# A change to a kernel

A Trainium2 kernel in raw Bass. Each change is traced through the code before it is run; then its result is given, and at the end why.

## The inputs

The reference program's inputs, by name, type and shape:

~~~text
x: float32 [1, 128, 256]
ctx_768: float32 [1, 12544, 192]
L0_xattn_Wq: float32 [256, 256]
L0_xattn_bq: float32 [256]
L0_xattn_Wk: float32 [192, 256]
L0_xattn_bk: float32 [256]
L0_xattn_Wv: float32 [192, 256]
L0_xattn_bv: float32 [256]
L0_xattn_W1: float32 [256, 512]
L0_xattn_b1: float32 [512]
L0_xattn_W2: float32 [512, 256]
L0_xattn_b2: float32 [256]
L0_attn_c_attn_w: float32 [256, 768]
L0_attn_c_attn_b: float32 [768]
L0_attn_c_proj_w: float32 [256, 256]
L0_attn_c_proj_b: float32 [256]
L0_ffn_Wg: float32 [256, 8]
L0_ffn_bg: float32 [8]
L0_ffn_W1: float32 [8, 256, 1024]
L0_ffn_b1: float32 [8, 1024]
L0_ffn_W2: float32 [8, 1024, 256]
L0_ffn_b2: float32 [8, 256]
L1_xattn_Wq: float32 [256, 1024]
L1_xattn_Wk: float32 [192, 1024]
L1_xattn_Wv: float32 [192, 1024]
L1_xattn_Wo: float32 [1024, 256]
L1_xattn_bo: float32 [256]
L1_attn_W: float32 [256, 256]
L1_ffn_router_kernel_DE: float32 [256, 8]
L1_ffn_kernel_gating_EDF: float32 [8, 256, 512]
L1_ffn_kernel_up_EDF: float32 [8, 256, 512]
L1_ffn_kernel_down_EFD: float32 [8, 512, 256]
~~~

## The kernel

This version passes the check below. Parts that the changes do not touch are left out, as marked.

~~~python
from contextlib import ExitStack
import numpy as np
import concourse.bass as bass
from concourse import mybir
F32 = mybir.dt.float32
F16 = mybir.dt.float16
ALU = mybir.AluOpType
ACT = mybir.ActivationFunctionType
AX = mybir.AxisListType
P = 128
EPS = 1e-5
H = 16
# ... lines 13 to 17 left out
        self.engine, self.sem, self.n = engine, sem, 0
# ... lines 19 to 24 left out
def by_rows(region, a, n):
    return region[:, 0:a * n].rearrange("p (a n) -> p a n", a=a)
def perceiver_kernel(nc, d, out):
    _, N_TOK, D = d["x"].shape
    _, M, C = d["ctx_768"].shape
    NE = d["L0_ffn_Wg"].shape[1]
    F0 = d["L0_ffn_W1"].shape[2]
    F1 = d["L1_ffn_kernel_gating_EDF"].shape[2]
    assert N_TOK == P and D == 2 * P and C == 192 and M % P == 0
# ... lines 34 to 37 left out
    CW = CH * C
# ... lines 39 to 43 left out
    NF, NF1 = F0 // P, F1 // P
    with ExitStack() as ctx:
        def sb(name, shape, dt):
            return ctx.enter_context(nc.sbuf_tensor(name, shape, dt))
        def sem(name):
            return ctx.enter_context(nc.semaphore(name))
        ctxT_a_hi = sb("ctxT_a_hi", [P, M], F16)
        ctxT_a_lo = sb("ctxT_a_lo", [P, M], F16)
        ctxT_b = sb("ctxT_b", [P, M], F16)
        q_all = sb("q_all", [P, 5, H * P], F16)
# ... lines 54 to 56 left out
        p16 = sb("p16", [P, 4, 8 * P], F16)
        p16_flat = p16[:, :, :].rearrange("p a b -> p (a b)")
        stage = sb("stage", [P, 4 * CW], F32)
        ctx16 = [stage[:, n * CW:(n + 1) * CW].bitcast(F16).rearrange("p (t c) -> p t c", t=CH)
                 for n in range(4)]
        tail = stage[:, 4096:4 * CW]
        bias2 = tail[0:8, 0:D]
        wg = tail[:, 256:272].rearrange("p (a n) -> p a n", a=2)
        bias_rows = tail[0:8, 272:272 + D]
        wv16 = sb("wv16", [P, 4, 1024], F16)
        v16 = sb("v16", [P, 2 * 8 * 130], F16)
# ... lines 68 to 70 left out
        x = sb("x_tok", [P, D], F32)
        xn = sb("xn", [P, D], F32)
        xnT = sb("xnT", [P, 2, P], F32)
        att = sb("att", [P, 1024], F32)
        ident = sb("ident", [P, P], F32)
        ident16 = sb("ident16", [P, P], F16)
# ... lines 77 to 88 left out
        def dram(name, shape, dt=F16):
# ... lines 90 to 92 left out
        ld_exp1 = [sem(f"ld_exp1_{e}") for e in range(NE)]
# ... lines 94 to 98 left out
        st_hi, st_low = ([sem(f"st_{part}{n}") for n in range(3)] for part in ("hi", "low"))
# ... lines 100 to 113 left out
        ln_var, ln_rstd, ln_xn, ln_turned, ln_made = (
            sem(n) for n in ("ln_var", "ln_rstd", "ln_xn", "ln_turned", "ln_made"))
# ... lines 116 to 120 left out
        keys_summed, keys_hi, keys_low = (sem(n) for n in ("keys_summed", "keys_hi", "keys_low"))
        values_summed, values_hi, values_hi_act, values_made = (
            sem(n) for n in ("values_summed", "values_hi", "values_hi_act", "values_made"))
        values0_summed, values0_out = sem("values0_summed"), sem("values0_out")
        sums_read = sem("sums_read")
        scored, exped, low_made, weighed, att_made = (
            sem(n) for n in ("scored", "exped", "low_made", "weighed", "att_made"))
        wo_turned, wo_in, att_parts = sem("wo_turned"), sem("wo_in"), sem("att_parts")
        low_placed = sem("low_placed")
        outT_made, outT_turned = sem("outT_made"), sem("outT_turned")
        tail_blank, cp_blank = sem("tail_blank"), sem("cp_blank")
        sa_centred, sa_exped, sa_turned, sa_copied = (
            sem(n) for n in ("sa_centred", "sa_exped", "sa_turned", "sa_copied"))
        sa_summed, sa_weighed, sa_scaled = (sem(n) for n in ("sa_summed", "sa_weighed", "sa_scaled"))
# ... lines 135 to 141 stand in the diff
        CL, row = {}, 0
        for name, n in (("L0_xattn_bq", 2), ("L0_xattn_bk", 2), ("L0_xattn_bv", 2), ("L0_xattn_b1", 4),
                        ("L0_attn_c_attn_b", 4), ("L0_ffn_b1", NE * F0 // P)):
            CL[name] = row
            row += n
        BR = {name: n for n, name in enumerate(("L0_xattn_b2", "L0_attn_c_attn_b", "L0_attn_c_proj_b",
                                                "L1_xattn_bo", "L0_ffn_bg"))}
        def col(name, i):
            return cols[:, CL[name] + i:CL[name] + i + 1]
        def row_select(name):
            return ident[0:8, BR[name]:BR[name] + 1].to_broadcast([8, P])
        class XA:
            pass
        L0, L1 = XA(), XA()
# ... lines 156 to 159 left out
        L0.running = W[:, 5568:9152].bitcast(F16).rearrange("p (h k) -> p h k", h=H // 2)
        L0.k_parts = [W[:, 9152 + 448 * n:9152 + 448 * (n + 1)].bitcast(F16) for n in range(6)]
        L0.copied = [p16_flat[:, n * CLEN:(n + 1) * CLEN] for n in range(3)]
# ... lines 163 to 165 left out
        L1.wq, L1.wk = stage[:, 0:2048], stage[:, 2048:4096]
        L1.wv, L1.wo = stage[:, 0:2048], stage[:, 2048:4096]
        L1.wv_low = wv16[:, 3, :], q_max[:, 0:1024]
        L1.wk16 = spare.rearrange("p (a n) -> p a n", a=4)
        L1.running = W[:, 8960:14336].bitcast(F16).rearrange("p (h k) -> p h k", h=H // 2)
        L1.k_parts = ([p16_flat[:, n * CLEN:(n + 1) * CLEN] for n in range(4)]
                      + [W[:, 14784 + 448 * n:14784 + 448 * (n + 1)].bitcast(F16) for n in range(2)])
        L1.copied = [r.bitcast(F16) for r in (att[:, 0:672], W[:, 7168:7840], W[:, 7840:8512])]
# ... lines 174 to 182 left out
        for L in (L0, L1):
            L.blocks = [(c, i) for g in range(L.ng) for c in range(NCH)
                        for i in range(g * (L.nI // L.ng), (g + 1) * (L.nI // L.ng))]
            L.place = {block: b for b, block in enumerate(L.blocks)}
# ... lines 187 to 205 left out
        shift_hi, shift_pair = small[:, 176:184].bitcast(F16), small[:, 144:176]
# ... lines 207 to 210 left out
        def turns_of0():
            turns = [("ab", 0, 0), ("lo", 0, 0), ("keys", 0, 0)]
            for c in range(NCH + 1):
                h = u = 0
                for kind in ORDER0:
# ... lines 216 to 218 left out
                    elif kind == "keys1" and c < NCH:
                        turns.append(("keys", 2 * c + 1, 0))
                    elif kind == "keys0" and c + 1 < NCH:
                        turns.append(("keys", 2 * (c + 1), 0))
                    elif kind in ("ab", "lo") and c + 1 < NCH:
                        turns.append((kind, c + 1, 0))
                    elif kind == "values" and c:
# ... lines 226 to 237 left out
        def pairs_of(L):
            pairs, before, last = [], [], {}
            for i, (kind, n, h) in enumerate(TURNS[L.n]):
# ... lines 241 to 293 left out
        KW0 = [r.bitcast(F16).rearrange("p (s k) -> p s k", s=8) for r in (stage[:, 0:3584], W[:, 1536:5120])]
        p_whole = [p16_flat.bitcast(F32), W[:, 5568:7616]]
# ... lines 296 to 302 left out
        KW1 = [[W[:, o:o + 3584].bitcast(F16).rearrange("p (h k) -> p h k", h=8) for o in (7168 * n, 7168 * n + 3584)]
# ... lines 304 to 312 left out
            o = (h % L1.per_bank) * L1.vw
            return ps[:, O1_BANK + h // L1.per_bank, o:o + L1.vw]
        def p_split(part, b, j):
            o = (2 * part + b) * 1024 + j * 512
            return p16_flat[:, o:o + 512]
        E0_STAGE = stage[:, 0:2048], stage[:, 2048:4096]
        E0_VALUES = W[:, 11200:13248], W[:, 13248:15296]
        E0_KEYS = W[:, 0:2048], W[:, 2048:4096]
        E0_PROBS = W[:, 4096:6144], p16_flat.bitcast(F32)
        EXPERT0 = 2 * (E0_STAGE, E0_VALUES, E0_KEYS, E0_PROBS)
        F1W = 2 * F1
        def raw1(e, n):
            if e < 6:
                return (ctxT_a_hi, ctxT_a_lo, ctxT_b)[n][:, 2 * F1W * e:2 * F1W * (e + 1)].bitcast(F32)
# ... lines 327 to 338 stand in the diff
        fuse_parts = [[scratch[:, o:o + 256].bitcast(F16).rearrange("p (f q) -> p f q", f=NF1)
                       for o in (2304 + 512 * n, 2560 + 512 * n)] for n in range(2)]
        wa, wr = by_rows(W[:, 14336:14848], 2, D), by_rows(W[:, 14848:14864], 2, NE)
        sa_attT = scratch[:, 0:2 * P].rearrange("p (a q) -> p a q", a=2)
        ff_hT = scratch[:, 256:256 + 4 * P].rearrange("p (a q) -> p a q", a=4)
        q_half = scratch[:, 0:512].rearrange("p (j a q) -> p j a q", j=2, a=2)
        kT = scratch[:, 512:768].rearrange("p (a q) -> p a q", a=2)
        sa_prob = scratch[:, 768:768 + 2048].rearrange("p (s q) -> p s q", s=H)
        sa_probT = scratch[:, 2816:2816 + 2048].rearrange("p (s q) -> p s q", s=H)
        v_tok = att[:, 512:512 + D + 16]
        per_sum, sa_out = scratch[:, 0:512], scratch[:, 512:1024]
        def sa_head(r, i):
            return 8 * (i // 2) + 2 * r + i % 2
        wT = scratch[0:8, 4480:4480 + P]
        WS = 32.0
        w2_parts = [[W[:, o:o + 1024].bitcast(F16).rearrange("p (f n) -> p f n", f=NF) for o in homes]
                    for homes in ((7616, 8640), (9664, 6144))]
        h_parts = [[t.rearrange("p (f q) -> p f q", f=NF) for t in homes]
                   for homes in ((v16[:, 0:1024], v16[:, 1024:2048]),
                                 (W[:, 10688:11200].bitcast(F16), att[:, 0:512].bitcast(F16)))]
        g_s = small[:, 224:232]
# ... lines 360 to 364 left out
        fuse = [scratch[:, 1024 * n:1024 * n + NF1 * P].rearrange("p (f q) -> p f q", f=NF1) for n in range(2)]
        sig = [scratch[:, 1024 * n + 512:1024 * n + 512 + NF1 * P] for n in range(2)]
        g_pr, g_w = small[:, 240:248], small[:, 248:256]
# ... lines 368 to 371 left out
        def sync(sp):
            def load_blocks(s, region, src):
                a, n = src.shape[0] // P, src.shape[1]
                sp.dma_start(by_rows(region, a, n), src.rearrange("(a p) n -> p a n", p=P)).then_inc(s, 16)
# ... lines 376 to 393 left out
            def wait_stores(L, c, g=0):
                for n, value in enumerate(part_stores(L, c, g)):
                    sp.wait_ge(st_hi[n], value)
                    sp.wait_ge(st_low[n], value)
            def load_keys0(c):
# ... lines 399 to 401 left out
                for r, part in enumerate((0, 1, 0)):
                    src = L0.dram[part][:, c * CLEN:(c + 1) * CLEN].rearrange("(s p) k -> p s k", p=32)
                    sp.dma_start(KW0[c % 2][32 * r:32 * (r + 1), :, :], src).then_inc(ld_keys[c % 2], 16)
            def store_values(c):
                for u, own in enumerate((slice(0, 4 * VT0), slice(4 * VT0, VROW))):
# ... lines 407 to 414 left out
            def load_keys1(n):
# ... lines 416 to 421 left out
                both, hi = KW1[n % 2]
                ks, rows = slice(c * CLEN, (c + 1) * CLEN), slice(g * 512, (g + 1) * 512)
                hi_rows = hi[0:64, :, :]
# ... lines 425 to 458 left out
            for name, lo, w in (("L0_xattn_b2", 0, D), ("L0_attn_c_attn_b", 2 * D, D), ("L0_attn_c_proj_b", 0, D),
                                ("L1_xattn_bo", 0, D), ("L0_ffn_bg", 0, NE)):
# ... lines 461 to 498 left out
            def load_part1(e, n):
                name = ("L1_ffn_kernel_gating_EDF", "L1_ffn_kernel_up_EDF", "L1_ffn_kernel_down_EFD")[n]
                load_blocks(ld_exp1[e], raw1(e, n), d[name][e])
            for b in range(L1.nB):
                store_keys(L1, b)
                if 0 <= b - EARLY < 24:
# ... lines 505 to 507 left out
                    both, hi = KW1[0]
                    dst = (both[0:64, h, :], both[64:P, h, :], hi[0:64, h, :])[part]
# ... lines 510 to 529 left out
        def gpsimd(pool):
            settle = Settle(pool, pool_own)
            def rsqrt_var(k):
                rstd = small[:, 8:9]
                pool.wait_ge(ln_var, k + 1)
                pool.tensor_tensor(rstd, rstd, minus_half[:, :], ALU.pow).then_inc(ln_rstd, 1)
            def split_weights16(w, dst, n, low=None):
                top, rest = w[:, 0:n], w[0:CB, n:2 * n]
                settle(pool.tensor_scalar(top, top, VS, None, ALU.mult))
                settle(pool.tensor_copy(dst[:, 0, :], top))
                settle(pool.tensor_tensor(dst[:, 1, :], top, dst[:, 0, :], ALU.subtract))
                settle(pool.tensor_scalar(rest, rest, VS, None, ALU.mult))
                settle(pool.tensor_copy(dst[0:CB, 2, :], rest))
                settle(pool.tensor_tensor(dst[0:CB, 3, :], rest, dst[0:CB, 2, :], ALU.subtract))
                ins = pool.tensor_copy(dst[CB:P, 2, :], rest)
                if low is not None:
                    ins = pool.tensor_copy(low, dst[0:CB, 3, :])
# ... lines 547 to 572 left out
            pool.tensor_scalar(bk_scaled, cols[:, bk:bk + 2], VS, None, ALU.mult).then_inc(bk_made, 1)
            pool.wait_ge(bk_made, 1)
            for g in range(2):
                pool.wait_ge(q_hi, g + 1)
                pool.tensor_tensor(q_two[:, g * 1024:(g + 1) * 1024].rearrange("p (h q) -> p h q", h=8),
                                   bc(q_rest[:, g, :], 1, [P, 8, P]), bc(head16[:, :], 2, [P, 8, P]),
                                   ALU.mult).then_inc(q_low, 1)
                pool.wait_ge(q_low, g + 1)
            hi, low, stack = (t.rearrange("p (g s n) -> p g s n", g=2, s=4) for t in (q_max, q_two, q_one))
            for i in range(4):
                rows = slice(32 * i, 32 * (i + 1))
                settle(pool.tensor_copy(stack[0:32, :, i, :], hi[rows, :, i, :]))
                settle(pool.tensor_copy(stack[32:64, :, i, :], hi[rows, :, i, :]))
                ins = pool.tensor_copy(stack[64:96, :, i, :], low[rows, :, i, :])
# ... lines 587 to 596 left out
            for c in range(POOL_SPLITS, NCH):
# ... lines 598 to 601 left out
                for t in range(CH):
                    ins = pool.tensor_tensor(ctx16[c % 4][:, t, C:2 * C], whole[:, t, :], ctx16[c % 4][:, t, 0:C],
                                             ALU.subtract)
# ... lines 605 to 625 left out
            hi, both = (t.rearrange("p (i j q) -> p i j q", i=8, j=2) for t in (q_max, q_one))
            for j in range(2):
                rows = slice(64 * j, 64 * (j + 1))
                settle(pool.tensor_copy(both[0:CB, :, j, :], hi[rows, :, j, :]))
                ins = pool.tensor_copy(both[CB:P, :, j, :], hi[rows, :, j, :])
                if j == 0:
                    settle(ins)
            ins.then_inc(q_placed, 1)
            pool.wait_ge(q_placed, 2)
            pool.wait_ge(ld_wv, WV_IN[1])
            settle(pool.memset(wv16[CB:P, 3, :].bitcast(F32), 0.0))
            settle(split_weights16(L1.wv, wv16[:, :, 0:1024], 1024))
            for n in range(2):
                pool.memset(v_tile(n)[:, :, L1.dh:L1.dh + 1], 1.0)
                ins = pool.memset(v_tile(n)[:, :, L1.dh + 1:L1.dh + 2], 0.0)
            ins.then_inc(wv_made, 1)
            pool.wait_ge(wv_made, 2)
            pool.wait_ge(max_scored, n_max(L1, NCH - 1, H // 2 - 1))
            settle(pool.memset(q_max[0:CB, 0:1024].bitcast(F32), 0.0))
            pool.tensor_copy(q_max[CB:P, 0:1024], wv16[0:CB, 3, :]).then_inc(low_placed, 1)
            pool.wait_ge(low_placed, 1)
# ... lines 647 to 653 stand in the diff
                    settle(pool.tensor_scalar(raw, raw, WS, None, ALU.mult))
                    settle(pool.tensor_copy(hi, raw))
                    pool.tensor_tensor(low, raw, hi, ALU.subtract).then_inc(w1_split, 1)
# ... lines 657 to 662 stand in the diff
            def turn_xn(k, bank):
                pe.wait_ge(ln_xn, k + 1)
                pe.transpose(ps[:, bank, 0:P], xn[:, 0:P], ident[:, :])
                pe.transpose(ps[:, bank, P:2 * P], xn[:, P:2 * P], ident[:, :]).then_inc(ln_turned, 1)
            def project_q(L):
                wq = by_rows(L.wq, 2, L.inner)
                pe.wait_ge(ld_w, PROJ_IN[L.n])
                pe.wait_ge(ln_made, 1 if L is L0 else 4)
                for i in range(L.nI):
                    o = ps[:, 7, i * P:(i + 1) * P] if L is L0 else ps[:, 6 + i // 4, i % 4 * P:(i % 4 + 1) * P]
                    for a in range(2):
                        ins = mm(o, wq[:, a, i * P:(i + 1) * P], xnT[:, a, :], a == 0, a == 1)
                    if L is L0 or i == L.nI - 1:
                        ins.then_inc(q_projected, 1)
            def turn_ab(c, slot):
                c16 = ctx16[c % 4]
                hi, b = (ps[:, 2 * slot + n, :].bitcast(F16) for n in range(2))
                pe.wait_ge(ctx_split, c + 1)
                for t in range(CH):
                    pe.transpose(hi[:, t * P:(t + 1) * P], c16[:, t, 0:P], ident16[:, :])
# ... lines 683 to 688 left out
            def turn_lo(c, slot):
                lo = ps[:, 2 * slot, :].bitcast(F16)
# ... lines 691 to 693 left out
            def project_keys(L, b, slot):
# ... lines 695 to 702 left out
                for n, (k0, k1) in enumerate(banks):
# ... lines 704 to 709 left out
                for n, (k0, k1) in enumerate(banks):
# ... lines 711 to 739 left out
            def first_pass(L):
                for i, (kind, n, h) in enumerate(TURNS[L.n]):
# ... lines 742 to 748 left out
                    elif kind == "lo":
                        turn_lo(n, slot)
                    elif kind == "keys":
# ... lines 752 to 755 left out
                    elif kind == "values":
                        values0(n, h, slot)
                    elif is_direct(L, h):
# ... lines 759 to 812 left out
            def score1(g, t, j):
# ... lines 814 to 821 left out
                both, hi = KW1[n % 2]
                for k in range(4):
# ... lines 824 to 827 left out
                    ins = mm(o, hi[:, hh, own], q_two[:, qs], False, True)
# ... lines 829 to 897 left out
            w1, w2 = wview(W1_OFF, 2, 512), wview(W2_OFF, 4, D)
# ... lines 899 to 902 left out
            mm(ps[:, 2, 0:D], row_select("L0_xattn_b2"), bias_rows, True, False)
            add_causal(1)
            pe.wait_ge(step_dve, D_HID)
            for f in range(4):
                ins = mm(ps[:, 2, 0:D], ff_hT[:, f, :], w2[:, f, :], False, f == 3)
# ... lines 908 to 911 left out
            ca = wview(CA_OFF, 2, 3 * D)
            mm(ps[:, 2, 0:D], row_select("L0_attn_c_attn_b"), bias_rows, True, False)
            pe.wait_ge(ln_made, 2)
            for bank, first in ((1, 0), (3, 2)):
                for n in range(2):
                    w = slice((first + n) * P, (first + n + 1) * P)
                    for a in range(2):
                        ins = mm(ps[:, bank, n * P:(n + 1) * P], ca[:, a, w], xnT[:, a, :], a == 0, a == 1)
                ins.then_inc(step_pe, 1)
            for a in range(2):
                ins = mm(ps[:, 2, 0:D], xnT[:, a, :], ca[:, a, 2 * D:3 * D], False, a == 1)
# ... lines 923 to 952 left out
            for r in range(4):
                pe.wait_ge(sa_scaled, r + 1)
                if r == 0:
                    mm(ps[:, 4, 0:D], row_select("L0_attn_c_proj_b"), bias_rows, True, False)
                ins = mm(ps[:, 4, 0:D], sa_out[:, r * P:(r + 1) * P], cp[:, r, :], False, r == 3)
# ... lines 958 to 960 left out
            pe.wait_ge(ln_made, 3)
            for a in range(2):
                ins = mm(ps[:, 1, 0:NE], xnT[:, a, :], wg[:, a, :], False, a == 1)
            ins.then_inc(gate_in, 1)
            def hidden0(e):
                b = e % 2
                w1 = by_rows(EXPERT0[e][0], 2, F0)
                pe.wait_ge(ld_exp0[e], 32)
                if e >= 2:
                    pe.wait_ge(hid_made, 2 * (e - 1))
                for k in range(NF // 4):
                    for j in range(4):
                        f = 4 * k + j
                        for a in range(2):
                            ins = mm(ps[:, 2 + 2 * b + k, j * P:(j + 1) * P], w1[:, a, f * P:(f + 1) * P], xnT[:, a, :],
                                     a == 0, a == 1)
                    ins.then_inc(hid_summed, 1)
            def down0(e):
                b = e % 2
                (hi, low), (w_hi, w_low) = h_parts[b], w2_parts[b]
                o = ps[:, 6 + b, 0:D]
# ... lines 982 to 984 left out
                for f in range(NF):
                    if f % 4 == 0:
                        pe.wait_ge(h_split, 2 * e + f // 4 + 1)
                    mm(o, hi[:, f, :], w_hi[:, f, :], f == 0, False)
                    mm(o, hi[:, f, :], w_low[:, f, :], False, False)
                    ins = mm(o, low[:, f, :], w_hi[:, f, :], False, f == NF - 1)
                ins.then_inc(exp_summed, 1)
            for e in range(NE + 1):
                if e < NE:
                    hidden0(e)
                if e == 0:
                    pe.wait_ge(gate_made, 1)
                    pe.transpose(ps[0:8, 0, 0:P], g_w, ident[:, :]).then_inc(step_pe, 1)
                if e == 1:
                    pe.wait_ge(step_act, A_WT)
                    mm(ps[:, 1, 0:D], wT, bias2, True, True).then_inc(step_pe, 1)
# ... lines 1001 to 1005 left out
            wo = by_rows(L1.wo, 8, D)
            pe.wait_ge(ld_w2, REST_IN[1])
            pe.wait_ge(wo_in, 1)
            mm(ps[:, 4, 0:D], row_select("L1_xattn_bo"), bias_rows, True, False)
            for a in range(4):
                mm(ps[:, 4, 0:D], attT1[:, a, :], wo[:, a, :], False, False)
            for n, parts in enumerate(((4,), (5, 6), (7,))):
# ... lines 1013 to 1018 left out
            for a in range(4, 8):
                if a in (4, 7):
                    pe.wait_ge(wo_in, 2 if a == 4 else 3)
                ins = mm(ps[:, 4, 0:D], attT1[:, a, :], wo[:, a, :], False, a == 7)
# ... lines 1023 to 1029 left out
            pe.wait_ge(ln_made, 5)
            for a in range(2):
                ins = mm(ps[:, 1, 0:P], xnT[:, a, :], xnT[:, a, :], a == 0, a == 1)
            ins.then_inc(step_pe, 1)
            pe.wait_ge(step_dve, D_MASK)
            pe.transpose(ps[:, 2, 0:P], mask, ident[:, :]).then_inc(step_pe, 1)
            pe.wait_ge(step_dve, D_KEPT)
            pe.transpose(ps[:, 5, 0:P], prob, ident[:, :]).then_inc(step_pe, 1)
            pe.wait_ge(step_act, A_MASKT)
            mm(ps[:, 6, 0:D], kept_maskT[:, P:2 * P], w_rows, True, True).then_inc(step_pe, 1)
            pe.wait_ge(step_act, A_KEPT)
            mm(ps[:, 3, 0:D], kept_maskT[:, 0:P], xn[:, :], True, True).then_inc(step_pe, 1)
            turn_xn(5, 0)
            pe.wait_ge(ln_made, 6)
            for a in range(2):
                ins = mm(ps[:, 1, 0:NE], xnT[:, a, :], wr[:, a, :], a == 0, a == 1)
# ... lines 1046 to 1072 stand in the diff
                o = ps[:, 6 + b, 0:D]
                pe.wait_ge(hid_made, 2 * NE + p + 1)
# ... lines 1075 to 1088 stand in the diff
                    hidden1(p)
                if p:
                    down1(p - 1)
        def scalar(act):
            def exp(out_, in_, scale=1.0):
                return act.activation(out_, in_, ACT.Exp, scale=scale)
            def copy_xnT(k, bank):
                act.wait_ge(ln_turned, k + 1)
                act.copy(xnT[:, :, :], ps[:, bank, 0:2 * P].rearrange("p (a b) -> p a b", a=2)).then_inc(ln_made, 1)
            def cast_chunk(c):
                act.wait_ge(ld_ctx[c % 3], 16 * (c // 3 + 1))
                if c >= 4:
                    act.wait_ge(lo_turned, c - 3)
                act.copy(ctx16[c % 4][:, :, 0:C],
# ... lines 1103 to 1136 left out
            def first_pass(L):
                for i, (kind, n, h) in enumerate(TURNS[L.n]):
                    if kind == "ab":
# ... lines 1140 to 1142 left out
                        act.copy(ctxT_a_hi[:, n * CLEN:(n + 1) * CLEN],
                                 ps[:, i % 4 * 2, :].bitcast(F16)[:, 0:CLEN]).then_inc(hi_out, 1)
                    elif kind == "keys":
# ... lines 1146 to 1150 left out
                    elif kind == "values":
                        values0_copy(n, h, PAIR[L.n][i])
                    elif kind == "max" and not is_direct(L, h):
# ... lines 1154 to 1167 left out
            def attend1():
                first_pass(L1)
                load_exp_table()
                for n, value in enumerate(part_stores(L1, NCH - 1, 1)):
# ... lines 1172 to 1206 left out
            act.copy(v_tok[:, 0:D], ps[:, 2, 0:D]).then_inc(step_act, 1)
# ... lines 1208 to 1216 left out
            def cast_w2(e):
# ... lines 1218 to 1220 left out
                act.activation(w2_parts[e % 2][0], by_rows(EXPERT0[e][1], NF, D), ACT.Copy, scale=WS).then_inc(w2_cast, 1)
# ... lines 1222 to 1225 left out
            def gelu0(e):
                b = e % 2
                for k in range(NF // 4):
# ... lines 1229 to 1235 left out
                    ins.then_inc(hid_made, 1)
            for e in range(NE):
# ... lines 1238 to 1241 left out
                elif e + 1 < NE:
                    cast_w2(e + 1)
            act.wait_ge(ld_w, PROJ_IN[1])
            act.wait_ge(rows_blank, 2)
            wk_b = L1.wk[0:CB, 1024:2048]
            act.activation(L1.wk16[:, 0, :], L1.wk[:, 0:1024], ACT.Copy, scale=VS)
            act.activation(L1.wk16[0:CB, 2, :], wk_b, ACT.Copy, scale=VS)
            act.activation(L1.wk16[CB:P, 2, :], wk_b, ACT.Copy, scale=VS).then_inc(wk_scaled, 1)
            copy_xnT(3, 6)
            act.wait_ge(q_projected, 3)
            act.wait_ge(rows_blank, 3)
            by_head = q_max.rearrange("p (b i j q) -> p b i j q", b=2, i=4, j=2)
            q4 = ps[:, 6:8, :].rearrange("p b (i q) -> p b i q", i=4)
            for j in range(2):
                rows = slice(64 * j, 64 * (j + 1))
                act.activation(by_head[rows, :, :, j, :], q4[rows], ACT.Copy, scale=0.125).then_inc(q_hi, 1)
            attend1()
# ... lines 1259 to 1264 stand in the diff
            act.wait_ge(step_dve, D_VMAX)
            act.activation(prob, ps[:, 1, 0:P], ACT.Exp, bias=small[:, 16:17], scale=1.0 / 16).then_inc(step_act, 1)
            act.wait_ge(step_pe, PE_MASKT)
            act.copy(kept_maskT[:, P:2 * P], ps[:, 2, 0:P]).then_inc(step_act, 1)
# ... lines 1269 to 1282 stand in the diff
                if op1 is None:
                    return dve.tensor_scalar(out_, a, s1, None, op0)
                return dve.tensor_scalar(out_, a, s1, s2, op0, op1)
            def tt(out_, a, b, op):
                return dve.tensor_tensor(out_, a, b, op)
            def layernorm(k):
                stats, mv, rstd = small[:, 0:6], small[:, 6:8], small[:, 8:9]
                settle(dve.bn_stats(stats, x[:, :]))
                settle(dve.bn_aggr(mv, stats))
                ts(rstd, mv[:, 1:2], EPS, None, ALU.add).then_inc(ln_var, 1)
                dve.wait_ge(ln_rstd, k + 1)
                ts(xn[:, :], x[:, :], mv[:, 0:1], rstd, ALU.subtract, ALU.mult).then_inc(ln_xn, 1)
            def residual(bank, value, n):
                dve.wait_ge(step_pe, value)
                tt(x[:, :], ps[:, bank, 0:D], x[:, :], ALU.add).then_inc(x_made, 1)
                dve.wait_ge(x_made, n)
            def split_chunk(c):
# ... lines 1300 to 1302 left out
                tt(ctx16[c % 4][:, :, C:2 * C], whole, ctx16[c % 4][:, :, 0:C], ALU.subtract).then_inc(ctx_split, 1)
            def keys_low_out(L, b, slot):
                n = L.k0 + b
                src = ps_row[:, 1024 * slot:1024 * slot + CLEN]
                hi, low = (k_part(L, b, part) for part in range(2))
# ... lines 1308 to 1310 left out
                if L is L0:
                    i = b % L.nI
                    ins = dve.scalar_tensor_tensor(out=low, in0=src, scalar=bk_scaled[:, i:i + 1], in1=hi,
                                                   op0=ALU.add, op1=ALU.subtract)
                else:
                    ins = tt(low, src, hi, ALU.subtract)
                ins.then_inc(keys_low, 1)
            def merge(L, c, h):
# ... lines 1319 to 1323 left out
                tt(own, own, L.copied[m % 3], ALU.max).then_inc(max_merged, 1)
            def first_pass(L):
                turns, first_maxima = TURNS[L.n], maxima1(0)
                for i in range(len(turns) + 2):
                    kind, n, h = turns[i] if i < len(turns) else ("end", 0, 0)
                    if kind == "ab":
# ... lines 1330 to 1332 left out
                        dve.tensor_copy(ctxT_b[:, n * CLEN:(n + 1) * CLEN],
                                        ps[:, i % 4 * 2 + 1, :].bitcast(F16)[:, 0:CLEN]).then_inc(b_out, 1)
                    elif kind == "lo":
                        dve.wait_ge(lo_turned, n + 1)
                        dve.tensor_copy(ctxT_a_lo[:, n * CLEN:(n + 1) * CLEN],
                                        ps[:, i % 4 * 2, :].bitcast(F16)[:, 0:CLEN]).then_inc(lo_out, 1)
                        if n == 0:
                            place_q0()
                    elif kind == "max" and is_direct(L, h):
# ... lines 1342 to 1359 left out
                if L is L0:
# ... lines 1361 to 1365 left out
                    for _ in range(4):
                        w //= 2
                        settle(tt(L.running[:, :, 0:w], L.running[:, :, 0:w], L.running[:, :, w:2 * w], ALU.max))
# ... lines 1369 to 1371 left out
                    settle(ts(mx_all, mx_all, -1.0 / VS, EXP_SHIFT, ALU.mult, ALU.add))
                    settle(dve.tensor_copy(shift_hi, mx_all))
                    dve.tensor_copy(shift_pair[:, 0:H], shift_hi)
                    tt(shift_pair[:, H:2 * H], mx_all, shift_hi, ALU.subtract).then_inc(shift_made, 1)
# ... lines 1376 to 1378 left out
                    for n in range(2):
                        heads = slice(8 * n, 8 * (n + 1))
                        tt(q_one[rows, n * 1024:(n + 1) * 1024].rearrange("p (h q) -> p h q", h=8),
                           bc(ps[rows, O0_BANK, 0:P], 1, [32, 8, P]), bc(by16[rows, heads], 2, [32, 8, P]),
                           ALU.mult).then_inc(rows_made, 1)
            def maxima1(g):
# ... lines 1385 to 1390 left out
                settle(tt(running[:, :, 0:MAXC], running[:, :, 0:MAXC], running[:, :, MAXC:2 * MAXC], ALU.max))
# ... lines 1392 to 1394 left out
                for _ in range(3):
                    w //= 2
                    settle(tt(heads[:, :, :, 0:w], heads[:, :, :, 0:w], heads[:, :, :, w:2 * w], ALU.max))
# ... lines 1398 to 1404 left out
                settle(tt(reduced, reduced, last, ALU.max))
                settle(ts(mx, mx, -1.0 / VS, EXP_SHIFT, ALU.mult, ALU.add))
# ... lines 1407 to 1409 left out
                tt(shift_pair[:, H + 8 * g:H + 8 * (g + 1)], mx, hi16, ALU.subtract).then_inc(shift_made, 1)
            def add_shifts(g, bank):
# ... lines 1412 to 1414 left out
                tt(q_two[rows, g * 1024:(g + 1) * 1024].rearrange("p (h q) -> p h q", h=8),
                   bc(ps[rows, bank, 0:P], 1, [32, 8, P]), bc(by16[rows, heads], 2, [32, 8, P]),
                   ALU.mult).then_inc(rows_made, 1)
            def place_q0():
                dve.wait_ge(q_projected, 2)
                dve.wait_ge(cols_made, 1)
                for g in range(2):
                    settle(ts(qT[:, g, :], ps[:, 7, g * P:(g + 1) * P], col("L0_xattn_bq", g), 0.25, ALU.add, ALU.mult))
                    settle(dve.tensor_copy(q_part[:, g, :], qT[:, g, :]))
                    tt(q_rest[:, g, :], qT[:, g, :], q_part[:, g, :], ALU.subtract)
                    tt(q_max[:, g * 1024:(g + 1) * 1024].rearrange("p (h q) -> p h q", h=8),
                       bc(q_part[:, g, :], 1, [P, 8, P]), bc(head16[:, :], 2, [P, 8, P]), ALU.mult).then_inc(q_hi, 1)
            def split_values1(i):
# ... lines 1428 to 1437 left out
                tt(v4[:, :, L1.dh + 2:L1.vw], vp, v4[:, :, 0:L1.dh], ALU.subtract).then_inc(values_made, 1)
            def normalise0():
# ... lines 1440 to 1444 left out
                settle(ts(inv, o[:, :, L0.dh], VS, None, ALU.mult))
                settle(dve.reciprocal(inv, inv))
                tt(att[:, 0:D].rearrange("p (h c) -> p h c", h=H), o[:, :, 0:L0.dh], bc(inv, 2, [P, H, L0.dh]),
                   ALU.mult).then_inc(att_made, 1)
            def normalise1(g):
# ... lines 1450 to 1452 left out
                for h0 in range(0, 8, per):
# ... lines 1454 to 1457 left out
                    ts(i, o[:, :, dh], VS, None, ALU.mult)
                    settle(dve.tensor_copy(a, o[:, :, 0:dh]))
                    if g:
                        dve.reciprocal(i, i)
                        settle(tt(a, o[:, :, dh + 2:vw], a, ALU.add))
                        tt(a, a, bc(i, 2, [P, nh, dh]), ALU.mult).then_inc(att_parts, 1)
                    else:
                        tt(a, o[:, :, dh + 2:vw], a, ALU.add).then_inc(sums_read, 1)
            def divide1():
# ... lines 1467 to 1470 left out
                tt(a, a, bc(inv, 2, [P, 8, L1.dh]), ALU.mult).then_inc(att_made, 1)
                dve.wait_ge(att_made, 2)
            def attend0():
# ... lines 1474 to 1477 left out
                ts(quarter, quarter, 0.25, None, ALU.mult)
                dve.memset(ones32, 1.0)
                normalise0()
            def attend1():
                first_pass(L1)
                second_maxima = maxima1(1)
                for g in range(2):
                    for t in range(NT):
# ... lines 1486 to 1489 left out
                        for j in range(2):
                            dve.wait_ge(exped, n_scored1(g, t, j))
                            tt(p_split(1, t % 2, j), s_bank(2 * i + j), p_split(0, t % 2, j),
                               ALU.subtract).then_inc(low_made, 1)
# ... lines 1494 to 1497 left out
            def gate(k, bank, second):
# ... lines 1499 to 1504 left out
                ts(g_pr, logits, mxe, None, ALU.subtract).then_inc(gate_pr, 1)
# ... lines 1506 to 1508 left out
                settle(ts(g_pr, g_pr, tot, None, ALU.mult))
                pj, pe_ = bc(g_pr, 1, [P, NE, NE]), bc(g_pr, 2, [P, NE, NE])
                tt(g3, pj, pe_, ALU.is_gt)
                settle(tt(q3, pj, pe_, ALU.is_equal))
                settle(tt(q3, q3, lower[:, :, :], ALU.mult))
                settle(tt(g3, g3, q3, ALU.add))
                settle(dve.tensor_reduce(rank, g3, AX.X, ALU.add))
                last = ts(rank, rank, 1.5, None, ALU.is_lt)
                if second:
                    settle(dve.tensor_reduce(mxe, g_pr, AX.X, ALU.max))
                    ts(g_pr, g_pr, mxe, None, ALU.subtract).then_inc(gate_pr, 1)
                    dve.wait_ge(gate_exped, 3)
                else:
                    settle(last)
                settle(tt(g_w, g_pr, rank, ALU.mult))
                settle(dve.tensor_reduce(tot, g_w, AX.X, ALU.add))
                if not second:
                    settle(ts(tot, tot, 1e-6, None, ALU.add))
                settle(dve.reciprocal(tot, tot))
                ts(g_w, g_w, tot, None, ALU.mult).then_inc(gate_made, 1)
# ... lines 1529 to 1535 stand in the diff
                dve.wait_ge(exp_added, first + p + 1)
            dve.memset(col_in, 0.0).then_inc(col_blank, 1)
            dve.wait_ge(constants, 1)
            dve.tensor_copy(ident16[:, :], ident[:, :]).then_inc(ident16_made, 1)
            dve.tensor_reduce(by16[:, :], ident[:, :].rearrange("p (a h) -> p h a", h=H), AX.X, ALU.add)
            dve.wait_ge(ld_x, 16)
            layernorm(0)
            split_chunk(0)
            split_chunk(1)
            attend0()
            dve.wait_ge(step_pe, PE_AT)
            ts(sa_attT[:, 0, :], ps[:, 0, 0:P], col("L0_xattn_bv", 0), None, ALU.add)
            ts(sa_attT[:, 1, :], ps[:, 0, P:2 * P], col("L0_xattn_bv", 1), None, ALU.add).then_inc(step_dve, 1)
# ... lines 1549 to 1554 left out
            dve.memset(v_tok[:, D:D + 16], 0.0)
            dve.wait_ge(step_pe, PE_Q)
            for a in range(2):
                for j in range(2):
                    ins = ts(q_half[:, j, a, :], ps[:, 1, a * P:(a + 1) * P], col("L0_attn_c_attn_b", a),
                             quarter[:, j:j + 1], ALU.add, ALU.mult)
# ... lines 1561 to 1563 left out
            for r in range(4):
# ... lines 1565 to 1567 left out
                tt(sa_prob[:, 4 * r:4 * (r + 1), :], scores, bc(own, 2, [P, 4, P]), ALU.subtract).then_inc(sa_centred, 1)
            for r in range(4):
# ... lines 1570 to 1573 left out
                tt(sa_out[:, own], ps[:, r, 0:P], per_sum[:, own], ALU.mult).then_inc(sa_scaled, 1)
            def split_w2(e):
                hi, low = w2_parts[e % 2]
                dve.wait_ge(w2_cast, e + 1)
                dve.scalar_tensor_tensor(out=low, in0=by_rows(EXPERT0[e][1], NF, D), scalar=WS, in1=hi, op0=ALU.mult,
                                         op1=ALU.subtract).then_inc(w2_split, 1)
            def split_hidden(e, k):
                own = slice(4 * k, 4 * (k + 1))
                hi, low = (t[:, own, :] for t in h_parts[e % 2])
                dve.wait_ge(hid_made, 2 * e + k + 1)
                if e >= 2:
                    dve.wait_ge(exp_summed, e - 1)
                settle(dve.tensor_copy(hi, hT2[e % 2][:, own, :]))
                tt(low, hT2[e % 2][:, own, :], hi, ALU.subtract).then_inc(h_split, 1)
# ... lines 1588 to 1591 left out
            ts(g_s, g_w, 1.0 / WS, None, ALU.mult)
# ... lines 1593 to 1606 left out
            dve.scalar_tensor_tensor(out=L1.wk16[:, 1, :], in0=wk_a, scalar=VS, in1=L1.wk16[:, 0, :],
                                     op0=ALU.mult, op1=ALU.subtract)
            for k in range(2):
                ins = dve.scalar_tensor_tensor(out=L1.wk16[k * CB:(k + 1) * CB, 3, :], in0=wk_b, scalar=VS,
                                               in1=L1.wk16[0:CB, 2, :], op0=ALU.mult, op1=ALU.subtract)
            ins.then_inc(wk_made, 1)
            dve.wait_ge(q_hi, 4)
            hi, low = (t.rearrange("p (b i j q) -> p b i j q", b=2, i=4, j=2) for t in (q_max, q_two))
            q4 = ps[:, 6:8, :].rearrange("p b (i q) -> p b i q", i=4)
            for j in range(2):
                rows = slice(64 * j, 64 * (j + 1))
                dve.scalar_tensor_tensor(out=low[0:CB, :, :, j, :], in0=q4[rows], scalar=0.125, in1=hi[rows, :, :, j, :],
                                         op0=ALU.mult, op1=ALU.subtract).then_inc(q_low, 1)
            attend1()
            wsum = small[:, 20:22]
            dve.wait_ge(ld_bias, GATE_IN)
            settle(dve.tensor_reduce(wsum, wa, AX.X, ALU.add))
            ts(wsum, wsum, 0.01, None, ALU.mult).then_inc(step_dve, 1)
            residual(4, PE_WO, 4)
            layernorm(4)
            tmx, ttot, spr = small[:, 16:17], small[:, 17:18], small[:, 19:20]
            dve.wait_ge(step_pe, PE_VS)
            settle(dve.tensor_reduce(tmx, ps[:, 1, 0:P], AX.X, ALU.max))
            ts(tmx, tmx, -1.0 / 16, None, ALU.mult).then_inc(step_dve, 1)
            dve.wait_ge(step_act, A_VEXP)
            settle(dve.tensor_reduce(ttot, prob, AX.X, ALU.add))
            settle(dve.reciprocal(ttot, ttot))
            settle(ts(prob, prob, ttot, None, ALU.mult))
            dve.scalar_tensor_tensor(out=mask, in0=prob, scalar=0.01, in1=prob, op0=ALU.is_lt,
                                     op1=ALU.mult).then_inc(step_dve, 1)
            dve.wait_ge(step_dve, D_MASK)
            tt(prob, prob, mask, ALU.subtract).then_inc(step_dve, 1)
            dve.wait_ge(step_dve, D_KEPT)
            settle(dve.tensor_reduce(spr, prob, AX.X, ALU.add))
            settle(ts(spr, spr, 1e-9, None, ALU.add))
            settle(dve.reciprocal(spr, spr))
            residual(6, PE_VMASK, 5)
            dve.wait_ge(step_pe, PE_VY)
            dve.scalar_tensor_tensor(out=x[:, :], in0=ps[:, 3, 0:D], scalar=spr, in1=x[:, :], op0=ALU.mult,
# ... lines 1646 to 1669 stand in the diff
        block = ctx.enter_context(nc.Block())
        block.sync(sync)
        block.gpsimd(gpsimd)
        block.tensor(tensor)
        block.scalar(scalar)
        block.vector(vector)
_OUTS = [((1, 128, 256), "float32")]
def kernel(**inputs):
    import numpy as _np
    import concourse.bacc as _bacc
    from concourse import mybir as _mybir
    from concourse.bass_utils import run_bass_kernel_spmd as _run
    nc = _bacc.Bacc("TRN2", target_bir_lowering=False, num_devices=1)
    arrays, args = {}, {}
# ... lines 1684 to 1692 left out
~~~

## The check

Each version is built for the chip and then run in the instruction-level simulator with its race detector on. The run must end, and the outputs must be finite and agree with the reference within bounds. A version can fail by a data race, a semaphore race, a deadlock, NaN or inf, wrong values, a read of memory that it has not written, or a refusal by the build. The simulator fills memory that was never written with NaN and refuses most reads of bytes that still belong to an earlier tile. The race detector takes semaphore waits and drains, with what follows from them, as order. Queue order serves between TensorE's matmuls and transposes, except in the row-tile case below; on another engine it does not order a compute instruction's write after an earlier compute instruction's read, whatever the distance. It also counts as data races, when nothing orders them, two engines on one PSUM bank and 32-partition quadrant, reads included; two matmuls from different row tiles of one tiling mode into one bank and quadrant; and two Pool instructions in which different Q7 cores both read or both write the same 16 partitions, the cores being counted from each operand's start partition. A wait on an engine's compute instruction covers its earlier compute instructions. Most reads of SBUF or PSUM bytes last written under another tensor's name are refused, padding included.

## Change 1, to the kernel above

~~~diff
--- before.py
+++ after.py
@@ -135,7 +135,7 @@
         step_pe, step_act, step_dve = sem("step_pe"), sem("step_act"), sem("step_dve")
         gate_in, gate_exped, gate_made, gate_pr = (sem(n) for n in ("gate_in", "gate_exped", "gate_made", "gate_pr"))
         x_made = sem("x_made")
-        w1_split, x_split = sem("w1_split"), sem("x_split")
+        w1_split, w1_cast, x_split = sem("w1_split"), sem("w1_cast"), sem("x_split")
         w2_cast, w2_split, h_split = (sem(n) for n in ("w2_cast", "w2_split", "h_split"))
         hid_summed, hid_made, hid_act, exp_summed, exp_added = (
             sem(n) for n in ("hid_summed", "hid_made", "hid_act", "exp_summed", "exp_added"))
@@ -327,12 +327,17 @@
             return W[:, F1W * (3 * (e - 6) + n):F1W * (3 * (e - 6) + n + 1)]
         def chunks_used(e):
             return min(-(-2 * F1W * (e + 1) // CLEN), NCH)
-        SPLIT = 5
+        POOLED = 5
+        ORDER1 = tuple(range(POOLED)) + (6, 7, 5)
         def parts1(e, n):
-            m = 3 * e + n
-            home = (raw1((m - 1) // 3, (m - 1) % 3) if m else stage[:, 0:F1W]).bitcast(F16)
+            if n or e in (5, 7):
+                m = 3 * e + n - 1
+                home = raw1(m // 3, m % 3).bitcast(F16)
+            elif e == 6:
+                home = p16_flat[:, 0:2 * F1W]
+            else:
+                home = raw1(e - 1, 2).bitcast(F16) if e else stage[:, 0:F1W].bitcast(F16)
             return home[:, 0:F1W], home[:, F1W:2 * F1W]
-        ORDER1 = (6, 7, 5) + tuple(range(SPLIT))
         LOADS1 = {4: ((0, 0), (0, 1)), 5: ((0, 2),), 6: ((1, 0), (1, 1)), 7: ((1, 2),), 8: ((2, 0), (2, 1)), 9: ((2, 2),),
                   11: ((3, 0), (3, 1)), 12: ((3, 2),), 13: ((4, 0), (4, 1), (4, 2))}
         xT_parts = [scratch[:, o:o + 128].bitcast(F16).rearrange("p (a q) -> p a q", a=2) for o in (2048, 2176)]
@@ -647,7 +652,7 @@
             pool.wait_ge(maxima_made, 3)
             pool.memset(KW1[1][1][CB:P, :, :].rearrange("p h k -> p (h k)").bitcast(F32), VS16).then_inc(keys_const, 1)
             pool.wait_ge(keys_const, 3)
-            for e in range(SPLIT):
+            for e in range(POOLED):
                 pool.wait_ge(ld_exp1[e], 48)
                 for n in range(3):
                     raw, (hi, low) = raw1(e, n), parts1(e, n)
@@ -657,6 +662,15 @@
                     pool.wait_ge(w1_split, 3 * e + n + 1)
             rsqrt_var(4)
             rsqrt_var(5)
+            pool.wait_ge(ln_rstd, 6)
+            for k, e in enumerate(ORDER1[POOLED:]):
+                for n in range(3):
+                    u = 3 * k + n
+                    raw, (hi, low) = raw1(e, n), parts1(e, n)
+                    pool.wait_ge(w1_cast, u + 1)
+                    pool.scalar_tensor_tensor(out=low, in0=raw, scalar=WS, in1=hi, op0=ALU.mult,
+                                              op1=ALU.subtract).then_inc(w1_split, 1)
+                    pool.wait_ge(w1_split, 3 * POOLED + u + 1)
         def tensor(pe):
             def mm(out_, lhsT, rhs, start, stop, **kw):
                 return pe.matmul(out_, lhsT, rhs, start=start, stop=stop, **kw)
@@ -1046,27 +1060,21 @@
             ins.then_inc(gate_in, 1)
             def hidden1(p):
                 e, b = ORDER1[p], p % 2
-                if e < SPLIT:
-                    pe.wait_ge(w1_split, 3 * (e + 1))
+                pe.wait_ge(w1_split, 3 * p + 3)
+                if p == 0:
                     pe.wait_ge(x_split, 1)
-                else:
-                    pe.wait_ge(ld_exp1[e], 48)
                 if p >= 2:
                     pe.wait_ge(hid_made, 2 * NE + p - 1)
                 for n in range(2):
                     o = ps[:, 2 + n + 2 * b, :]
-                    w = by_rows(raw1(e, n), 2, F1)
-                    w_hi, w_low = (by_rows(t, 2, F1) for t in parts1(e, n)) if e < SPLIT else (None, None)
+                    w_hi, w_low = (by_rows(t, 2, F1) for t in parts1(e, n))
                     for f in range(NF1):
                         fs = slice(f * P, (f + 1) * P)
                         for a in range(2):
-                            if e < SPLIT:
-                                x_hi, x_low = (t[:, a, :] for t in xT_parts)
-                                mm(o[:, fs], w_hi[:, a, fs], x_hi, a == 0, False)
-                                mm(o[:, fs], w_hi[:, a, fs], x_low, False, False)
-                                ins = mm(o[:, fs], w_low[:, a, fs], x_hi, False, a == 1)
-                            else:
-                                ins = mm(o[:, fs], w[:, a, fs], xnT[:, a, :], a == 0, a == 1)
+                            x_hi, x_low = (t[:, a, :] for t in xT_parts)
+                            mm(o[:, fs], w_hi[:, a, fs], x_hi, a == 0, False)
+                            mm(o[:, fs], w_hi[:, a, fs], x_low, False, False)
+                            ins = mm(o[:, fs], w_low[:, a, fs], x_hi, False, a == 1)
                     ins.then_inc(hid_summed, 1)
             def down1(p):
                 e, b = ORDER1[p], p % 2
@@ -1075,14 +1083,11 @@
                 if p >= 2:
                     pe.wait_ge(exp_added, NE + p - 1)
                 for f in range(NF1):
-                    if e < SPLIT:
-                        hi, low = (t[:, f, :] for t in fuse_parts[b])
-                        w_hi, w_low = (by_rows(t, NF1, D)[:, f, :] for t in parts1(e, 2))
-                        mm(o, hi, w_hi, f == 0, False)
-                        mm(o, hi, w_low, False, False)
-                        ins = mm(o, low, w_hi, False, f == NF1 - 1)
-                    else:
-                        ins = mm(o, fuse[b][:, f, :], by_rows(raw1(e, 2), NF1, D)[:, f, :], f == 0, f == NF1 - 1)
+                    hi, low = (t[:, f, :] for t in fuse_parts[b])
+                    w_hi, w_low = (by_rows(t, NF1, D)[:, f, :] for t in parts1(e, 2))
+                    mm(o, hi, w_hi, f == 0, False)
+                    mm(o, hi, w_low, False, False)
+                    ins = mm(o, low, w_hi, False, f == NF1 - 1)
                 ins.then_inc(exp_summed, 1)
             for p in range(NE + 1):
                 if p < NE:
@@ -1259,6 +1264,13 @@
             for n, (a, b, bank) in enumerate(((0, 4, 3), (4, 7, 0), (7, 8, 1))):
                 act.wait_ge(wo_turned, n + 1)
                 act.copy(attT1[:, a:b, :], ps[:, bank, 0:(b - a) * P].rearrange("p (a q) -> p a q", q=P)).then_inc(wo_in, 1)
+            def cast_w1(u):
+                e, n = ORDER1[POOLED + u // 3], u % 3
+                raw, hi = raw1(e, n), parts1(e, n)[0]
+                act.wait_ge(ld_exp1[e], 48)
+                if u:
+                    act.wait_ge(w1_split, 3 * POOLED + u)
+                act.activation(hi, raw, ACT.Copy, scale=WS).then_inc(w1_cast, 1)
             act.wait_ge(step_pe, PE_WROWS)
             act.copy(w_rows, ps[:, 7, 0:D]).then_inc(step_act, 1)
             copy_xnT(4, 0)
@@ -1269,14 +1281,17 @@
             act.wait_ge(step_pe, PE_KEPT)
             act.copy(kept_maskT[:, 0:P], ps[:, 5, 0:P]).then_inc(step_act, 1)
             copy_xnT(5, 0)
+            cast_w1(0)
             gate(1, True)
             for p in range(NE):
-                e, b = ORDER1[p], p % 2
+                b = p % 2
                 act.wait_ge(hid_summed, 2 * NE + 2 * p + 1)
                 if p >= 2:
                     act.wait_ge(hid_made, 2 * NE + p - 1)
                 act.activation(sig[b], ps[:, 2 + 2 * b, :], ACT.Silu,
-                               scale=1.0 / WS if e < SPLIT else 1.0).then_inc(hid_act, 1)
+                               scale=1.0 / WS).then_inc(hid_act, 1)
+                for u in range(2 * p + 1, min(2 * p + 3, 9)):
+                    cast_w1(u)
         def vector(dve):
             settle = Settle(dve, dve_own)
             def ts(out_, a, s1, s2, op0, op1=None):
@@ -1529,7 +1544,7 @@
                 dve.wait_ge(gate_made, k + 1)
             def add_expert(p, first):
                 e, b = ORDER1[p] if first else p, p % 2
-                g = g_s if not first or e < SPLIT else g_w
+                g = g_s
                 dve.wait_ge(exp_summed, first + p + 1)
                 dve.scalar_tensor_tensor(out=x[:, :], in0=ps[:, 6 + b, 0:D], scalar=g[:, e:e + 1], in1=x[:, :],
                                          op0=ALU.mult, op1=ALU.add).then_inc(exp_added, 1)
@@ -1646,24 +1661,22 @@
                                      op1=ALU.add).then_inc(x_made, 1)
             dve.wait_ge(x_made, 6)
             layernorm(5)
+            dve.wait_ge(ln_made, 6)
+            settle(dve.tensor_copy(xT_parts[0], xnT[:, :, :]))
+            tt(xT_parts[1], xnT[:, :, :], xT_parts[0], ALU.subtract).then_inc(x_split, 1)
             gate(1, 1, True)
             ts(g_s, g_w, 1.0 / WS, None, ALU.mult)
-            settle(dve.tensor_copy(xT_parts[0], xnT[:, :, :]))
-            tt(xT_parts[1], xnT[:, :, :], xT_parts[0], ALU.subtract).then_inc(x_split, 1)
             for p in range(NE):
-                e, b = ORDER1[p], p % 2
+                b = p % 2
                 up, sg, flat = ps[:, 3 + 2 * b, :], sig[b], fuse[b].rearrange("p f q -> p (f q)")
                 dve.wait_ge(hid_act, p + 1)
                 dve.wait_ge(hid_summed, 2 * NE + 2 * p + 2)
                 if p >= 2:
                     dve.wait_ge(exp_summed, NE + p - 1)
-                if e < SPLIT:
-                    hi, low = fuse_parts[b]
-                    settle(dve.scalar_tensor_tensor(out=flat, in0=up, scalar=1.0 / WS, in1=sg, op0=ALU.mult, op1=ALU.mult))
-                    settle(dve.tensor_copy(hi, fuse[b]))
-                    tt(low, fuse[b], hi, ALU.subtract).then_inc(hid_made, 1)
-                else:
-                    tt(flat, up, sg, ALU.mult).then_inc(hid_made, 1)
+                hi, low = fuse_parts[b]
+                settle(dve.scalar_tensor_tensor(out=flat, in0=up, scalar=1.0 / WS, in1=sg, op0=ALU.mult, op1=ALU.mult))
+                settle(dve.tensor_copy(hi, fuse[b]))
+                tt(low, fuse[b], hi, ALU.subtract).then_inc(hid_made, 1)
                 if p:
                     add_expert(p - 1, NE)
             add_expert(NE - 1, NE)
~~~

### Trace

1. Hunks in order.
 - Semaphores: `w1_cast` is new.
 - Layout: `SPLIT` becomes `POOLED = 5`; `ORDER1` becomes (0,1,2,3,4,6,7,5); `parts1` gains homes for experts 5 to 7, among them `p16_flat[:, 0:2 * F1W]`.
 - Pool: a loop of nine `scalar_tensor_tensor` after `rsqrt_var(5)`.
 - TensorE: `hidden1` and `down1` always take the fp16 triples, waiting `w1_split >= 3p+3`, and `x_split` at p = 0.
 - ScalarE: `cast_w1(u)`, one call before the gate and two after each Silu; the Silu scale is always 1/WS.
 - VectorE: `add_expert` always uses `g_s`; the `xT_parts` split moves ahead of the gate; the loop always splits `fuse`.

2. Sizes. `sig[b]` has `NF1 * P` columns and is the output for a 512-column bank, so F1 = 512 and F1W = 1024. `raw1` is 1024 fp32 columns and a home is 2048 fp16 columns, halved as hi and low. `p16_flat` has 4 × 1024 = 4096 fp16 columns, so 0:2048 lies inside it. No SBUF is added.

3. Homes for experts 0 to 4. The old formula gave `raw1` of part m-1, or stage for m = 0. The new one gives (0,0) stage, (1,0) `raw1(0, 2)`, and (4,2) m = 13, which is `raw1(4, 1)`. These are the same homes.

4. Homes for the rest.
 - u=0 (6,0): p16. u=1 (6,1): `raw1(6, 0)`. u=2 (6,2): `raw1(6, 1)`.
 - u=3 (7,0): m = 20, `raw1(6, 2)`. u=4 and u=5: `raw1(7, 0)` and `raw1(7, 1)`.
 - u=6 (5,0): m = 14, `raw1(4, 2)`. u=7 and u=8: `raw1(5, 0)` and `raw1(5, 1)`.
 No home overlaps its own source. `raw1(4, 2)` is no home of expert 4, whose parts lie in `raw1(3, 2)`, `raw1(4, 0)` and `raw1(4, 1)`.

5. Can a cast overwrite a source that Pool still reads? `cast_w1(u)` waits `w1_split >= 15 + u`, and Pool's split u-1 brings the count to 15 + (u-1) + 1 = 15 + u. At u=1 that is 16, at u=3 it is 18, at u=8 it is 23. For u=6 the home `raw1(4, 2)` was last read at count 15, far earlier. ScalarE's own read in cast u-1 is also ordered: Pool waited `w1_cast >= u` before that split. Pool's low half goes into the same old source after `pool.wait_ge(w1_cast, u + 1)`. Closed both ways.

6. DMA arrival: `act.wait_ge(ld_exp1[e], 48)` covers three loads of 16. Pool does not wait on `ld_exp1` for 5 to 7, but its `w1_cast` wait carries ScalarE's wait. The home `raw1(4, 2)` was loaded under Pool's own wait on `ld_exp1[4]`, ahead of count 15.

7. Is p16 free at cast 0? Its users were the probabilities from `p_split`, plus the L1 `k_parts`. ScalarE has waited `step_pe >= PE_KEPT` and, through `copy_xnT(5, 0)`, `ln_turned >= 6`. Both come from TensorE instructions after the weighing matmuls, and a wait on them covers those earlier reads. The key stores were waited for in `attend1` through `part_stores(L1, NCH - 1, 1)`. VectorE's `p_split` writes in p16 carry `low_made`; TensorE's wait on it is not printed. Pool's low half follows ScalarE through `w1_cast`. Whether an alias in the lines left out also uses p16 cannot be seen.

8. Deadlock, first trip. Pool splits 0 to 4 (count 15), does both `rsqrt_var`, waits `ln_rstd >= 6`, which its own six increments meet, then `w1_cast >= 1`. ScalarE issues cast 0 after `copy_xnT(5, 0)`, which needs TensorE's transposes, VectorE's `layernorm(5)` and Pool's `rsqrt_var(5)`, already past. No cycle.

9. Deadlock, later trips. Silu(0) needs `hid_summed` 2NE+1, from `hidden1(0)` at `w1_split >= 3` and `x_split`. VectorE sets `x_split` after `ln_made >= 6` and before its gate, so TensorE is not held by the gate. After p = 0 come casts 1, 2; p = 1: 3, 4; p = 2: 5, 6; p = 3: 7, 8; p = 4: `range(9, 9)` is empty. Cast 2 needs split 1, which needs only cast 1. `hidden1(5)` needs 18, that is u = 0 to 2; `hidden1(7)` needs 24, that is u = 8, cast after Silu(3). Silu(3) needs `hid_made` 2NE+2 from p = 1, which no late cast holds. All counts are reached.

10. Semaphore races: `w1_split` is raised by Pool alone, in its queue and with a self wait each time; `w1_cast` by ScalarE alone, with a Pool handshake between increments. Neither threshold can be filled by another source.

11. The moved `xT_parts` write. It reads `xnT` after `dve.wait_ge(ln_made, 6)`, which was added. Its bytes are scratch 2048 to 2304; `fuse` and `sig` end at 2048 and `fuse_parts` start at 2304. Does the gate, now later, overwrite them? `g_pr` and `g_w` are in `small`; the places of `g3` and `q3` are not printed, so this cannot be settled further. TensorE waits `x_split` at p = 0, and its program order serves p = 1 to 7.

12. The fuse loop. At p ≥ 2 VectorE waits `exp_summed >= NE + p - 1`, the end of `down1(p-2)`, before rewriting `fuse` and `fuse_parts` of that parity. TensorE had waited `hid_made` there, so VectorE's own earlier reads are ordered also. `sig[b]` is guarded by ScalarE's wait on `hid_made >= 2NE+p-1`. `flat` and `hi` are settled before `low`. PSUM banks stay 2+2b, 3+2b and 6+b with the same waits.

13. `ts(g_s, ...)` carries no increment and is followed at once by the loop. Is `g_s` ordered for `add_expert(0)` at p = 1? The settled `scalar_tensor_tensor` and `tensor_copy` of p = 0 stand between, and a wait on a later VectorE instruction covers it.

14. Values. Weights carry WS for every expert: Silu is scaled by 1/WS, `up` by 1/WS, and the down output by `g_s = g_w / WS`. The low part is `raw * WS - hi` on an unscaled raw, since experts 5 to 7 are not scaled in place. The triples match experts 0 to 4. `ORDER1[p]` picks the gate column.

15. New operands. ScalarE Copy from fp32 SBUF to fp16 SBUF is legal as used for `w2_parts`. Pool's `scalar_tensor_tensor` has only SBUF operands from partition 0 and an immediate scalar, so no PSUM and no core mismatch. The printed Pool code uses this instruction nowhere else; the Trainium skill does not say whether Pool takes it. This is the main open point for the build.

16. Weighing. No printed line gives a race, a cycle or a scale error. The riskiest access is `cast_w1` overwriting the previous raw part, closed by `act.wait_ge(w1_split, 3 * POOLED + u)`. Remaining doubts are a build refusal of Pool's new instruction, then a hidden alias of scratch or p16. The forecast is a pass.

Verdict before the run: it passes the check (chance of passing: 75 in 100).

### Result

The version was refused by the build.

~~~text
ValueError: I-1678: Engine Pool is invalid for TensorScalarPtr instruction. Must be DVE. A scalar_tensor_tensor runs only on the Vector engine (DVE), and the compiler refuses the program. Use nc.vector.scalar_tensor_tensor
  line 1703, in kernel: perceiver_kernel(nc, args, out)
  line 1685, in perceiver_kernel: block.gpsimd(gpsimd)
  line 671, in gpsimd: pool.scalar_tensor_tensor(out=low, in0=raw, scalar=WS, in1=hi, op0=ALU.mult,
~~~

## Trying a fix

Step 15 left this open. I-1678 at line 671 is the added `pool.scalar_tensor_tensor`: the build takes it only on DVE. Pool needs `raw * WS - hi` from instructions it has: `tensor_scalar`, then `tensor_tensor`, as its loop for experts 0 to 4 uses.

~~~diff
--- before.py
+++ after.py
@@ -669,6 +669,6 @@
                     raw, (hi, low) = raw1(e, n), parts1(e, n)
                     pool.wait_ge(w1_cast, u + 1)
-                    pool.scalar_tensor_tensor(out=low, in0=raw, scalar=WS, in1=hi, op0=ALU.mult,
-                                              op1=ALU.subtract).then_inc(w1_split, 1)
+                    settle(pool.tensor_scalar(raw, raw, WS, None, ALU.mult))
+                    pool.tensor_tensor(low, raw, hi, ALU.subtract).then_inc(w1_split, 1)
                     pool.wait_ge(w1_split, 3 * POOLED + u + 1)
         def tensor(pe):
~~~

Both instructions already run on Pool in the same loop form. The new write to `raw` follows ScalarE's read through `w1_cast >= u + 1`, and `settle` orders it before the subtraction. The next cast waits for `w1_split`, whose counts stay the same. Scaling by 32 keeps the values. What remains is a fault hidden by the refusal, such as an unseen alias of `p16` or of the moved `xT_parts`; a pass is likely. Chance of passing: 82 in 100.

The patched version passed the check.

The pass confirms that the call was the only thing the check refused, and that Pool can make the low part with `tensor_scalar` and `tensor_tensor`; the patched version was not run on a chip. The patch cures the fault. It keeps the split on Pool and gives up the fused form: each of the nine parts takes one more Pool instruction and is scaled in place. No other printed Pool line needs mending.

## Why change 1 failed

The rule is that a `scalar_tensor_tensor` runs only on the Vector engine, and it comes from the message. The refusal looks at the instruction and its engine, so no order, count or operand can lift it. Before the change every printed call was on `dve`, and Pool spelled the same arithmetic out in separate instructions.

On a chip. The build refuses this version, so no program exists and nothing reaches a chip.

On a chip. The build refuses this version, so no program exists and nothing reaches a chip.

The trace in hindsight. Step 15 reached the deciding line and let it go. It judged operands, partitions and the immediate, called the instruction "the main open point for the build", and step 16 still forecast a pass.

The printed code gave a strong hint, though not the rule itself. Where Pool needs the same scaled remainder, it takes three instructions: `pool.tensor_scalar(raw, raw, WS, None, ALU.mult)`, a `tensor_copy`, and `pool.tensor_tensor(low, raw, hi, ALU.subtract)`; `split_weights16` does likewise.

Recounted, the homes, the thresholds 16, 18, 23 and 24, and the scratch range 2048 to 2304 are right. Step 1 is loose in giving two casts after each Silu: only p = 0 to 3 have them. Step 7's list of p16 users is incomplete: `L0.copied`, `p_whole` and `E0_PROBS` are printed aliases of `p16_flat` too, and the step does not order them. Step 14's unscaled `raw` holds for the failing version; in the patched version Pool scales it first.

The refusal left the ordering arguments untested. The patched version ran with the same casts, homes and waits, and the check found no fault in them.

To carry over. When a change issues an instruction on an engine that no printed line uses it on, check that the engine accepts that instruction before tracing its order; `scalar_tensor_tensor` is for the Vector engine only, and Pool code that spells out the same arithmetic in separate instructions is a warning.
